# A change to a kernel

A Trainium2 kernel in raw Bass. Each change is traced through the code before it is run; then its result is given, and at the end why.

## The inputs

From the reference program:

~~~python
kernel_name = 'mk_gnn_resnorm_d4_gnn_r32_eda0b3'
~~~

The reference program's inputs, by name, type and shape:

~~~text
x: float32 [3125, 64]
src: int32 [100000]
dst: int32 [100000]
edge_attr_16: float32 [100000, 16]
edge_attr_64: float32 [100000, 64]
edge_attr_9: float32 [100000, 9]
edge_type_64: int32 [100000]
edge_weight1: float32 [100000, 1]
L0_gnn_W_l: float32 [64, 64]
L0_gnn_b_l: float32 [64]
L0_gnn_W_r: float32 [64, 64]
L0_gnn_b_r: float32 [64]
L0_gnn_W_e: float32 [16, 64]
L0_gnn_att: float32 [4, 16]
L0_gnn_bias: float32 [64]
L0_gnn_gamma: float32 [64]
L0_gnn_beta: float32 [64]
L1_gnn_Wq: float32 [64, 128]
L1_gnn_Cqk: float32 [64, 9, 128]
L1_gnn_Cv: float32 [64, 9, 128]
L1_gnn_k_w1: float32 [64, 64]
L1_gnn_k_b1: float32 [64]
L1_gnn_k_w2: float32 [64, 128]
L1_gnn_k_b2: float32 [128]
L1_gnn_v_w1: float32 [64, 64]
L1_gnn_v_b1: float32 [64]
L1_gnn_v_w2: float32 [64, 128]
L1_gnn_v_b2: float32 [128]
L1_gnn_W_out: float32 [128, 64]
L1_gnn_W_self: float32 [64, 64]
L1_gnn_gamma: float32 [64]
L1_gnn_beta: float32 [64]
L2_gnn_Wq: float32 [64, 64]
L2_gnn_bq: float32 [64]
L2_gnn_Wk: float32 [64, 64]
L2_gnn_bk: float32 [64]
L2_gnn_Wv: float32 [64, 64]
L2_gnn_bv: float32 [64]
L2_gnn_Wo: float32 [64, 64]
L2_gnn_bo: float32 [64]
L2_gnn_Wf: float32 [64, 64]
L2_gnn_bf: float32 [64]
L2_gnn_gamma: float32 [64]
L2_gnn_beta: float32 [64]
L3_gnn_basis: float32 [64, 64, 64]
L3_gnn_comp: float32 [64, 64]
L3_gnn_bias: float32 [64]
L3_gnn_res_w: float32 [64, 64]
L3_gnn_res_b: float32 [64]
L3_gnn_gamma: float32 [64]
L3_gnn_beta: float32 [64]
~~~

## The kernel

This version passes the check below. Parts that the changes do not touch are left out, as marked.

~~~python
import concourse.bass as bass
from concourse import mybir
from contextlib import ExitStack
F32 = mybir.dt.float32
I32 = mybir.dt.int32
BF16 = mybir.dt.bfloat16
F32R = mybir.dt.float32r
ALU = mybir.AluOpType
ACT = mybir.ActivationFunctionType
AX = mybir.AxisListType
NODES, EDGES, D = 3125, 100000, 64
P = 128
# ... lines 13 to 15 left out
C = 8
J = 784
NCH = J // C
EPAD = P * J
# ... lines 20 to 22 left out
HEADS = [4, 8, 4, 4]
SUMS = [68, 136, 68, 64]
ROW = [s + h for s, h in zip(SUMS, HEADS)]
# ... lines 26 to 39 left out
def graph_kernel(nc, x, dst_shifted, src, ea16, ea64t, ea9t, etype, ew, w64, we, cfix, w2, b1, b2, wout, vecs, basis,
# ... lines 41 to 51 left out
    relidx = dram("relidx", [P, J], I32)
# ... lines 53 to 56 left out
    def unique(name):
        uses[name] = uses.get(name, 0) + 1
        return name if uses[name] == 1 else f"{name}_{uses[name]}"
    top = ExitStack()
    with top:
        def sb(name, shape, dt=F32, ctx=top):
            return ctx.enter_context(nc.sbuf_tensor(unique(name), shape, dt))
# ... lines 64 to 72 left out
        SAME = sb("SAME", [P, J])
        BREAK = sb("BREAK", [P, J])
# ... lines 75 to 82 left out
        parked = top.enter_context(nc.semaphore("parked"))
# ... lines 84 to 88 left out
        def phase_semaphore(name):
            sem = nc.alloc_semaphore(unique(name))
            open_semaphores.append(sem)
            return sem
# ... lines 93 to 98 left out
        class Steps:
            def __init__(self, eng, sem, base=0):
                self.eng, self.sem, self.base, self.n = eng, sem, base, 0
            def do(self, ins):
                ins.then_inc(self.sem, 1)
                self.n += 1
                return ins
            def wait(self, back=0):
                self.eng.wait_ge(self.sem, self.base + (self.n - back))
# ... lines 108 to 118 left out
        def wait(eng, sem, value):
            if not isinstance(value, int) or value > 0:
                eng.wait_ge(sem, value)
                if eng is nc.sync and not isinstance(value, int):
                    eng.sem_inc(parked, 1)
# ... lines 124 to 129 left out
        BLANKS = J // 56
        spread_zeroed = top.enter_context(nc.semaphore("spread_zeroed"))
        carries_nulled = top.enter_context(nc.semaphore("carries_nulled"))
        segments = dst_shifted[0:EPAD].rearrange("(q s) -> q s", s=SEG)
        with ExitStack() as ctx:
            def s(name):
                return phase_semaphore(name)
            DSTX = sb("DSTX", [P, 2, J], I32, ctx)
            NEXT = sb("NEXT", [P, 2], I32, ctx)
            TYPES = sb("TYPES", [P, 2, J], I32, ctx)
            RIDX = sb("RIDX", [P, J], I32, ctx)
# ... lines 141 to 147 left out
            FB = ctx.enter_context(nc.psum_tensor(unique("FB"), [P, 512], F32))
            PR = [ctx.enter_context(nc.psum_tensor(unique(f"PR{b}"), [P, 512], F32)) for b in range(2)]
# ... lines 150 to 156 left out
            with nc.Block() as block:
                @block.sync
                def _(sp):
                    sp.dma_start(DSTX[:, 0, :], dst_shifted[1:1 + EPAD].rearrange("(p j) -> p j", j=J))\
                      .then_inc(dst_in, 16)
                    sp.dma_start(DSTX[:, 1, :], dst_shifted[0:EPAD].rearrange("(p j) -> p j", j=J))\
                      .then_inc(dst_in, 16)
                    sp.dma_start(NEXT[:, :], dst_shifted[1 + J:1 + J + EPAD].rearrange("(p j) -> p j", j=J)[:, 0:2])\
# ... lines 165 to 213 left out
                def _(v):
# ... lines 215 to 234 left out
                    st.do(nc.vector.tensor_tensor(ST[:, 5, 0:1], DSTX[:, 0, 0:1], DSTX[:, 0, J - 1:J],
# ... lines 236 to 279 left out
        def project(weights, n_out, biases, tables, keep, spread_at=None, spread_tab=spread, width=64):
            per = 512 // n_out
            units = [(k, min(per, K - k)) for k in range(0, K, per)]
            with ExitStack() as ctx:
# ... lines 284 to 287 left out
                PT = [ctx.enter_context(nc.psum_tensor(unique(f"PT{b}"), [P, 512], F32)) for b in range(2)]
                PO = [ctx.enter_context(nc.psum_tensor(unique(f"PO{b}"), [P, 512], F32)) for b in range(4)]
# ... lines 290 to 359 left out
        def project_relations():
            with ExitStack() as ctx:
# ... lines 362 to 371 left out
                PT = [ctx.enter_context(nc.psum_tensor(unique(f"PT{b}"), [P, 512], F32)) for b in range(2)]
                PO = [ctx.enter_context(nc.psum_tensor(unique(f"PO{b}"), [P, 512], F32)) for b in range(6)]
# ... lines 374 to 418 left out
                        pe.wait_ge(rel_lo, 8)
                        for u in range(K * 8):
                            k, g = u // 8, u % 8
                            if u >= 6:
                                w = u - 6
                                pe.wait_ge(act_copied if w % 2 == 0 else dve_copied, w // 2 + 1)
                            for n, w in enumerate((whi, wlo)):
                                last = nc.tensor.matmul(PO[u % 6][:, :], XT2[:, k * P:(k + 1) * P],
                                                        w[:, g * 512:(g + 1) * 512], start=(n == 0), stop=(n == 1))
                            last.then_inc(m_done, 1)
                    @block.scalar
                    def _(act):
                        for g, (k0, m) in enumerate(GROUPS):
                            act.wait_ge(t_done, g + 1)
                            nc.scalar.activation(XT[:, k0 * P:(k0 + m) * P], PT[g % 2][0:64, 0:m * P], ACT.Copy)\
                              .then_inc(t_copied, 1)
                            nc.scalar.activation(XT2[:, k0 * P:(k0 + m) * P], PT[g % 2][:, 0:m * P], ACT.Copy)\
                              .then_inc(t_copied, 1)
                        for g in range(8):
                            act.wait_ge(rel_w, g + 1)
                            nc.scalar.activation(WHI[:, :, 8 * g:8 * g + 8], by_relation(PO[g % 4]), ACT.Copy)\
                              .then_inc(rel_hi, 1)
                        for u in range(0, K * 8, 2):
                            k, g = u // 8, u % 8
                            act.wait_ge(m_done, u + 1)
                            if k >= 2 and g == 0:
                                act.wait_ge(stored[k % 2], 16 * (k // 2))
                            nc.scalar.activation(YS[k % 2][:, g * 512:(g + 1) * 512], PO[u % 6][:, :], ACT.Copy)\
                              .then_inc(act_copied, 1)
                    @block.vector
                    def _(v):
                        for g, (k0, m) in enumerate(GROUPS):
                            v.wait_ge(t_copied, 2 * g + 2)
                            lo = XT2[64:128, k0 * P:(k0 + m) * P]
                            nc.vector.tensor_tensor(lo, PT[g % 2][64:128, 0:m * P], lo.bitcast(F32),
                                                    ALU.subtract).then_inc(t_split, 1)
                        for g in range(8):
                            v.wait_ge(rel_hi, g + 1)
                            nc.vector.tensor_tensor(WLO[:, :, 8 * g:8 * g + 8], by_relation(PO[g % 4]),
                                                    WHI[:, :, 8 * g:8 * g + 8].bitcast(F32),
                                                    ALU.subtract).then_inc(rel_lo, 1)
                        for r in range(4):
                            m = min(8 * r + 8, K) - 8 * r
                            v.wait_ge(res_done, r + 1)
                            nc.vector.tensor_tensor(
                                KEEP[:, 8 * r:8 * r + m, :], PT[r % 2][:, 0:m * 64].rearrange("p (k n) -> p k n", k=m),
                                vec("res_b").unsqueeze(1).to_broadcast([P, m, 64]), ALU.add).then_inc(res_copied, 1)
                        v.wait_ge(res_copied, 4)
                        nc.vector.tensor_scalar(KEEP[:, :, :], KEEP[:, :, :], 0.0, None, ALU.max)\
                          .then_inc(res_copied, 1)
                        for u in range(1, K * 8, 2):
                            k, g = u // 8, u % 8
                            v.wait_ge(m_done, u + 1)
                            if k >= 2 and g == 1:
                                v.wait_ge(stored[k % 2], 16 * (k // 2))
                            nc.vector.tensor_copy(YS[k % 2][:, g * 512:(g + 1) * 512], PO[u % 6][:, :])\
                              .then_inc(dve_copied, 1)
                    @block.sync
                    def _(sp):
                        for a in range(2):
                            sp.dma_start(BASIS[:, 64 * a:64 * a + 64, :], basis).then_inc(basis_in, 16)
                        for k in range(K):
                            sp.wait_ge(act_copied, 4 * k + 4)
                            sp.wait_ge(dve_copied, 4 * k + 4)
                            sp.dma_start(rel_v[k, :, :], YS[k % 2][:, :]).then_inc(stored[k % 2], 16)
                        sp.wait_ge(stored[0], 16 * ((K + 1) // 2))
                        sp.wait_ge(stored[1], 16 * (K // 2))
        def row_view(tab, t):
            return tab.rearrange("(p j) f -> p j f", j=J)[:, bass.ds(t * C, C), :]
        def before(n, b):
            return n - (1 - b)
        class Edges:
            def __init__(self, ctx, layer, tables, indices):
                self.layer, self.tables, self.indices = layer, tables, indices
                self.H, self.R = HEADS[layer], SUMS[layer]
                self.FE = self.H * CH
                self.weights = self.R > self.FE
                self.running_max = layer < 2
                self.ctx = ctx
                self.N_READY = 9 if layer == 0 else 7
# ... lines 499 to 508 stand in the diff
                self.T1 = sb("T1", [P, C, self.FE], F32, ctx)
                self.idx_in, self.attr_in, self.stored = (
                    [self.sem(f"{name}{b}") for b in range(2)] for name in ("idx_in", "attr_in", "stored"))
                self.rows_in = [[self.sem(f"rows{g}_in{b}") for b in range(2)] for g in range(len(tables))]
                self.ready, self.a_steps, self.b_steps = self.sem("ready"), self.sem("a_steps"), self.sem("b_steps")
                self.args_ready, self.exps_ready = self.sem("args_ready"), self.sem("exps_ready")
                self.decays_ready, self.scanned = self.sem("decays_ready"), self.sem("scanned")
# ... lines 516 to 523 stand in the diff
                    self.raw_turned, self.held, self.expanded = (self.sem("raw_turned"), self.sem("held"),
                                                                 self.sem("expanded"))
                    self.x_steps, self.first_in = self.sem("x_steps"), self.sem("first_in")
            def sem(self, name):
# ... lines 528 to 533 stand in the diff
                fills = [(SC[1][:, :, :], 0.0), (MS[1][:, :, :], NEG), (self.BR[:, :, :], NEG)]
                fills += [(self.DEC[b][:, :, :], 0.0) for b in range(2)]
                if self.layer == 0:
                    fills += [(self.HOLD[b][:, :, :], 0.0) for b in range(2)]
                fills += [(self.OUT[b][:, :, self.R:], 0.0) for b in range(2)]
                for ap, value in fills:
                    nc.gpsimd.memset(ap, value).then_inc(self.ready, 1)
                assert len(fills) == self.N_READY, len(fills)
            def first_rows(self, pool, table):
                pool.indirect_dma_start(out=self.FIRST[:, :], out_offset=None, in_=table,
                                        in_offset=bass.IndirectOffsetOnAxis(ap=FIRST_DST[:, 0:1], axis=0))\
                    .then_inc(self.first_in, 16)
            def load_spread(self, sp, t, n, b, first):
                if not first:
                    wait(sp, self.raw_turned, t - 1)
                sp.dma_start(self.RAW[b][:, :, :], row_view(spread, t)).then_inc(self.raw_in[b], 16)
            def turn(self, act, t, n, b, first):
                wait(act, self.raw_in[b], (n + 1) * 16)
                if not first:
                    wait(act, self.expanded, t - 1)
                nc.scalar.activation(self.XI[b][:, :, 1:1 + C], self.RAW[b][:, :, :].rearrange("p j f -> p f j"),
                                     ACT.Copy).then_inc(self.raw_turned, 1)
                if self.layer == 2:
                    self.same_factors(act, t, b, first)
                else:
                    act.sem_inc(parked, 1)
                    nc.scalar.activation(self.HOLD[b][:, :, 1:1 + C],
                                         SAME[:, bass.ds(t * C, C)].unsqueeze(1).to_broadcast([P, 64, C]),
                                         ACT.Copy).then_inc(self.held, 1)
            def expand(self, v, t, n, b, first):
                st = Steps(v, self.x_steps, t)
                if first:
                    wait(v, self.first_in, 16)
# ... lines 567 to 575 stand in the diff
                    wait(v, self.held, t + 1)
                flat = lambda ap: ap.rearrange("p f j -> p (f j)")
                nc.vector.tensor_tensor_scan(flat(self.XE[b][:, :, :]), flat(self.HOLD[b][:, 0:64, :]),
                                             flat(self.XI[b][:, :, :]), 0.0, ALU.mult, ALU.add)\
                    .then_inc(self.expanded, 1)
                wait(v, self.expanded, t + 1)
            def gathers(self, pool):
                def step(t, n, b, first, last):
                    wait(pool, self.idx_in[b], (n + 1) * (16 * len(self.indices)))
                    if not first:
                        wait(pool, self.scanned, t - 1)
                    pool.sem_inc(parked, 1)
                    for c in range(C):
                        for g, (tab, _, which) in enumerate(self.tables):
                            pool.indirect_dma_start(
                                out=self.G[g][b][:, c, :], out_offset=None, in_=tab,
                                in_offset=bass.IndirectOffsetOnAxis(ap=self.IDX[which][b][:, c:c + 1], axis=0),
                            ).then_inc(self.rows_in[g][b], 16)
                chunks(pool, step)
            def load_indices(self, sp, t, n, b, first):
                if not first:
                    for g in range(len(self.tables)):
                        wait(sp, self.rows_in[g][b], n * (16 * C))
                for name, source in self.indices.items():
                    sp.dma_start(self.IDX[name][b][:, :], source[:, bass.ds(t * C, C)])\
                      .then_inc(self.idx_in[b], 16)
            def maxima(self, v, st, t, n, b, first):
                nc_v, H = nc.vector, self.H
                st.do(nc_v.tensor_copy(self.LG[:, :, 0:1], MS[1 - b][:, 0:H, C:C + 1]))
                st.wait()
                if not first:
                    wait(v, self.copied_out, (t - 1) * 2)
                flat = lambda ap: ap.rearrange("p h j -> p (h j)")
                st.then(nc_v.tensor_tensor_scan(flat(MS[b][:, 0:H, :]), flat(self.BR[:, :, :]),
                                                flat(self.LG[:, :, :]), 0.0, ALU.add, ALU.max))
                if not first:
                    wait(v, self.exps_ready, t)
                st.do(nc_v.tensor_tensor(self.ARG[:, 0, :, :], MS[b][:, 0:H, 0:C], MS[b][:, 0:H, 1:1 + C],
                                         ALU.subtract))
                st.then(nc_v.tensor_tensor(self.ARG[:, 1, :, :], self.LG[:, :, 1:1 + C], MS[b][:, 0:H, 1:1 + C],
                                           ALU.subtract))
                nc_v.tensor_tensor(self.ARG[:, 0, :, :], self.ARG[:, 0, :, :], self.BR[:, :, 1:1 + C], ALU.add)\
                    .then_inc(self.args_ready, 1)
            def breaks(self, st, t):
                st.do(nc.vector.tensor_scalar(self.BR[:, :, 1:1 + C],
                                              BREAK[:, bass.ds(t * C, C)].unsqueeze(1)
                                              .to_broadcast([P, self.H, C]), 1.0, None, ALU.mult))
            def sums(self, v, t, n, b, first, rows, weight=None):
                H, FE, R = self.H, self.FE, self.R
                st = Steps(v, self.b_steps, t * (3 if self.weights else 2))
                wait(v, self.decays_ready, (t + 1) * self.n_decays())
                if self.layer == 2:
                    wait(v, self.exps_ready, t + 1)
                if weight is None:
                    w = self.EX[b][:, 1, :, :].unsqueeze(2).to_broadcast([P, H, CH, C])
                    st.do(nc.vector.tensor_tensor(
                        self.MSG[:, 0:FE, 1:1 + C].rearrange("p (h c) j -> p h c j", c=CH),
                        rows.rearrange("p j (h c) -> p h c j", c=CH), w, ALU.mult))
                    st.do(nc.vector.tensor_copy(self.MSG[:, FE:R, 1:1 + C], self.EX[b][:, 1, :, :]))
                else:
                    st.do(nc.vector.tensor_tensor(self.MSG[:, :, 1:1 + C], rows.rearrange("p j f -> p f j"),
                                                  weight.unsqueeze(1).to_broadcast([P, FE, C]), ALU.mult))
                st.do(nc.vector.tensor_copy(self.MSG[:, :, 0:1], SC[1 - b][:, 0:R, C:C + 1]))
                st.wait()
                if not first:
                    wait(v, self.copied_out, (t - 1) * self.n_copies())
                flat = lambda ap: ap.rearrange("p r j -> p (r j)")
                nc.vector.tensor_tensor_scan(flat(SC[b][:, 0:R, :]), flat(self.DEC[b][:, :, :]),
                                             flat(self.MSG[:, :, :]), 0.0, ALU.mult, ALU.add)\
                    .then_inc(self.scanned, 1)
                wait(v, self.scanned, t + 1)
            def n_decays(self):
                return 2 if self.running_max else 1
            def n_copies(self):
                return 2 if self.running_max else 1
            def factors(self, act, t, n, b, first):
                H, FE, R = self.H, self.FE, self.R
                if self.layer != 3:
                    wait(act, self.args_ready, t + 1)
                if not first:
                    wait(act, self.scanned, t - 1)
                if self.running_max:
                    nc.scalar.activation(self.EX[b][:, :, :, :], self.ARG[:, :, :, :], ACT.Exp)\
                      .then_inc(self.exps_ready, 1)
                    wait(act, self.exps_ready, t + 1)
                    decay = self.EX[b][:, 0, :, :]
                    nc.scalar.activation(self.DEC[b][:, 0:FE, 1:1 + C].rearrange("p (h c) j -> p h c j", c=CH),
                                         decay.unsqueeze(2).to_broadcast([P, H, CH, C]), ACT.Copy)\
                      .then_inc(self.decays_ready, 1)
                    nc.scalar.activation(self.DEC[b][:, FE:R, 1:1 + C], decay, ACT.Copy)\
                      .then_inc(self.decays_ready, 1)
                    return
                if self.layer == 2:
                    nc.scalar.activation(self.EX[b][:, 1, :, :], self.ARG[:, 1, :, :], ACT.Exp)\
# ... lines 670 to 672 left out
            def same_factors(self, act, t, b, first):
# ... lines 674 to 676 left out
                nc.scalar.activation(self.DEC[b][:, :, 1:1 + C],
                                     SAME[:, bass.ds(t * C, C)].unsqueeze(1).to_broadcast([P, self.R, C]),
                                     ACT.Copy)\
                  .then_inc(self.decays_ready, 1)
            def store_rows(self, act, t, n, b, early):
                R, H = self.R, self.H
# ... lines 683 to 685 left out
                nc.scalar.activation(self.OUT[b][:, :, 0:R], SC[b][:, 0:R, 1:1 + C].rearrange("p r j -> p j r"),
                                     ACT.Copy).then_inc(self.copied_out, 1)
                if self.running_max:
                    nc.scalar.activation(self.OUT[b][:, :, R:R + H],
                                         MS[b][:, 0:H, 1:1 + C].rearrange("p r j -> p j r"), ACT.Copy)\
                      .then_inc(self.copied_out, 1)
                wait(act, self.copied_out, (t + 1) * self.n_copies())
                act.dma_start(row_view(scan_tabs[self.layer], t), self.OUT[b][:, :, :])\
# ... lines 694 to 697 left out
        def edges_0(src_ap):
            with ExitStack() as ctx:
                e = Edges(ctx, 0, [(xl_tab, 64, "src")], {"src": src_ap})
                ATTR = e.pair("ATTR", [P, C, 16])
                ATTR_T = sb("ATTR_T", [P, P], F32, ctx)
                WE8 = sb("WE8", [P, C, 64], F32, ctx)
                EAT = e.pair("EAT", [P, 512])
                HT = e.pair("HT", [P, 2, 512])
                WKV = e.pair("WKV", [P, C, 256])
# ... lines 707 to 713 left out
                attr_t, attr_c, projected, we_in, cleared = (e.sem("attr_t"), e.sem("attr_c"), e.sem("projected"),
                                                             e.sem("we_in"), e.sem("cleared"))
                proj_used = e.sem("proj_used")
                w_in, w2_blank, b2_steps, b2_in = e.sem("w_in"), e.sem("w2_blank"), e.sem("b2_steps"), e.sem("b2_in")
                ZQ = sb("ZQ", [P, C, 128], F32, ctx)
                zq_ready, spread_q_zeroed = e.sem("zq_ready"), e.sem("spread_q_zeroed")
                eat_in, wkv_stored = ([e.sem(f"{name}{b}") for b in range(2)] for name in ("eat_in", "wkv_stored"))
                hidden, rectified, wkv_done, wkv_out = (e.sem("hidden"), e.sem("rectified"), e.sem("wkv_done"),
                                                        e.sem("wkv_out"))
                with nc.Block() as block:
# ... lines 724 to 851 left out
                    def _(v):
# ... lines 853 to 861 left out
                        def logits(t, n, b, first):
                            T, LG = e.T1, e.LG
                            st = Steps(v, e.a_steps, t * 9)
                            wait(v, e.rows_in[0][b], (n + 1) * (16 * C))
                            st.then(nc.vector.tensor_tensor(T[:, :, :], e.G[0][b][:, :, :],
                                                            e.XE[b][:, :, 1:1 + C].rearrange("p f j -> p j f"),
                                                            ALU.add))
                            wait(v, projected, t + 1)
                            nc.vector.tensor_tensor(T[:, :, :], T[:, :, :],
                                                    PROJ[:, :].rearrange("p (j f) -> p j f", j=C),
                                                    ALU.add).then_inc(proj_used, 1)
                            wait(v, proj_used, t + 1)
                            st.then(nc.vector.scalar_tensor_tensor(out=T[:, :, :], in0=T[:, :, :], scalar=0.2,
                                                                   in1=T[:, :, :], op0=ALU.mult, op1=ALU.max))
                            st.then(nc.vector.tensor_tensor(T[:, :, :], T[:, :, :],
                                                            vec("att").unsqueeze(1).to_broadcast([P, C, 64]),
                                                            ALU.mult))
                            if not first:
                                wait(v, e.args_ready, t)
                            e.breaks(st, t)
                            st.do(nc.vector.tensor_reduce(LG[:, :, 1:1 + C].rearrange("p h j -> p j h"),
                                                          T[:, :, :].rearrange("p j (h c) -> p j h c", c=CH),
                                                          AX.X, ALU.add))
                            e.maxima(v, st, t, n, b, first)
                            assert st.n == 9, st.n
                        def step(t, n, b, first, last):
                            e.expand(v, t, n, b, first)
                            logits(t, n, b, first)
                            e.sums(v, t, n, b, first, e.G[0][b][:, :, :])
                        chunks(v, step)
        def edges_2(src_ap):
            with ExitStack() as ctx:
                e = Edges(ctx, 2, [(kv_tab, 128, "src")], {"src": src_ap})
                with nc.Block() as block:
                    @block.sync
                    def _(sp):
                        def step(t, n, b, first, last):
                            e.load_indices(sp, t, n, b, first)
                            e.load_spread(sp, t, n, b, first)
                        chunks(sp, step)
                    @block.gpsimd
                    def _(pool):
                        e.constants()
                        e.first_rows(pool, q2_tab)
                        e.gathers(pool)
                    @block.scalar
                    def _(act):
                        wait(act, e.ready, e.N_READY)
                        def step(t, n, b, first, last):
                            if first:
                                e.turn(act, t, n, b, True)
                            e.factors(act, t, n, b, first)
                            if not last:
                                e.turn(act, t + 1, n + b, 1 - b, False)
                            e.store_rows(act, t, n, b, first)
                        chunks(act, step)
                        e.drain_stores(act)
                    @block.vector
                    def _(v):
                        wait(v, e.ready, e.N_READY)
                        def scores(t, n, b, first):
                            st = Steps(v, e.a_steps, t * 3)
                            wait(v, e.rows_in[0][b], (n + 1) * (16 * C))
                            st.then(nc.vector.tensor_tensor(e.T1[:, :, :], e.G[0][b][:, :, 0:64],
                                                            e.XE[b][:, :, 1:1 + C].rearrange("p f j -> p j f"),
                                                            ALU.mult))
                            st.then(nc.vector.tensor_reduce(e.LG[:, :, 0:C].rearrange("p h j -> p j h"),
                                                            e.T1[:, :, :].rearrange("p j (h c) -> p j h c", c=CH),
                                                            AX.X, ALU.add))
                            st.then(nc.vector.tensor_scalar(e.LG[:, :, 0:C], e.LG[:, :, 0:C], 1.0 / D ** 0.5, -5.0,
                                                            ALU.mult, ALU.max))
                            if not first:
                                wait(v, e.exps_ready, t)
                            nc.vector.tensor_scalar(e.ARG[:, 1, :, :], e.LG[:, :, 0:C], 5.0, None, ALU.min)\
                              .then_inc(e.args_ready, 1)
                        def step(t, n, b, first, last):
                            e.expand(v, t, n, b, first)
                            scores(t, n, b, first)
                            e.sums(v, t, n, b, first, e.G[0][b][:, :, 64:128])
                        chunks(v, step)
# ... lines 942 to 953 stand in the diff
                        e.constants()
                        e.gathers(pool)
                    @block.scalar
                    def _(act):
                        wait(act, e.ready, e.N_READY)
                        def step(t, n, b, first, last):
                            e.factors(act, t, n, b, first)
                            e.store_rows(act, t, n, b, first)
                        chunks(act, step)
                        e.drain_stores(act)
                    @block.vector
# ... lines 965 to 970 stand in the diff
                        chunks(v, step)
        def edges_1(src_ap):
            with ExitStack() as ctx:
                e = Edges(ctx, 1, [(x1_tab, 128, "src")], {"src": src_ap})
                WKV = e.pair("WKV", [P, C, 256])
                Q = e.pair("Q", [P, C, 128])
                FIRST_Q = sb("FIRST_Q", [P, 128], F32, ctx)
                SRC = sb("SRC", [P, J], I32, ctx)
                HERE = e.pair("HERE", [P, C], I32)
                SAME_HERE = e.pair("SAME_HERE", [P, C])
                SHB, XF = e.pair("SHB", [P, 5, C * P]), e.pair("XF", [P, 5, C * P])
                RW = e.pair("RW", [P, C, 256])
                CF = sb("CF", [P, 5, 256], F32, ctx)
                XT = ctx.enter_context(nc.psum_tensor(unique("XT"), [P, C * P], F32))
                COLS = [e.bank(f"COLS{i}") for i in range(4)]
                turned, made = e.sem("turned"), e.sem("made")
                sh_in = [e.sem(f"sh_in{b}") for b in range(2)]
                col_done, col_used = e.sem("col_done"), e.sem("col_used")
                wkv_in, q_in = ([e.sem(f"{name}{b}") for b in range(2)] for name in ("wkv_in", "q_in"))
                first_q_in, q_steps, q_expanded = e.sem("first_q_in"), e.sem("q_steps"), e.sem("q_expanded")
                w_in, cleared = e.sem("w_in"), e.sem("cleared")
                src_in, here = e.sem("src_in"), e.sem("here")
                asked, weighted = e.sem("asked"), e.sem("weighted")
                with nc.Block() as block:
                    @block.sync
                    def _(sp):
                        sp.dma_start(SRC[:, :], src_ap).then_inc(src_in, 16)
                        for ap, source in ((CF[:, 0:4, :], cfix[0:512, :].rearrange("(k p) n -> p k n", p=P)),
                                           (CF[0:64, 4, :], cfix[512:576, :])):
                            sp.dma_start(ap, source).then_inc(w_in, 16)
                        def step(t, n, b, first, last):
                            if not first:
                                wait(sp, made, t * 2 - 2)
                            sp.dma_start(SHB[b][0:64, :, :].rearrange("p k n -> p (k n)"),
                                         ea9t[bass.ds(t, 1), 0, :].to_broadcast([64, 5 * C * P]))\
                              .then_inc(sh_in[b], 16)
                            sp.dma_start(SHB[b][64:128, 0:4, :].rearrange("p k n -> p (k n)"),
                                         ea9t[bass.ds(t, 1), 1, 0:4 * C * P].to_broadcast([64, 4 * C * P]))\
                              .then_inc(sh_in[b], 16)
                            if not first:
                                wait(sp, col_used, t * 4 - 4)
                            sp.dma_start(WKV[b][:, :, :], row_view(wkv_tab, t)).then_inc(wkv_in[b], 16)
                            if not first:
                                wait(sp, q_expanded, t)
                                wait(sp, asked, t - 1)
                            sp.dma_start(Q[b][:, :, :], row_view(spread_q, t)).then_inc(q_in[b], 16)
                        chunks(sp, step)
                    @block.gpsimd
                    def _(pool):
                        e.constants()
                        pool.indirect_dma_start(out=FIRST_Q[:, :], out_offset=None, in_=q1_tab,
                                                in_offset=bass.IndirectOffsetOnAxis(ap=FIRST_DST[:, 0:1], axis=0))\
                            .then_inc(first_q_in, 16)
                        wait(pool, src_in, 16)
                        def messages(t, n, b):
                            wait(pool, e.exps_ready, t + 1)
                            wait(pool, col_used, t * 4 + 4)
                            wait(pool, e.scanned, t)
                            nc.gpsimd.tensor_tensor(
                                e.MSG[:, 0:128, 1:1 + C].rearrange("p (h c) j -> p h c j", c=CH),
                                RW[b][:, :, 128:256].rearrange("p j (h c) -> p h c j", c=CH),
                                e.EX[b][:, 1, :, :].unsqueeze(2).to_broadcast([P, 8, CH, C]), ALU.mult)\
                              .then_inc(weighted, 1)
                        def step(t, n, b, first, last):
                            if not first:
                                wait(pool, e.rows_in[0][b], n * (16 * C))
                                wait(pool, q_expanded, t - 1)
                            nc.gpsimd.tensor_copy(HERE[b][:, :], SRC[:, bass.ds(t * C, C)]).then_inc(here, 1)
                            nc.gpsimd.tensor_copy(SAME_HERE[b][:, :], SAME[:, bass.ds(t * C, C)]).then_inc(here, 1)
                            wait(pool, here, t * 2 + 2)
                            if not first:
                                wait(pool, turned, t - 1)
                            pool.sem_inc(parked, 1)
                            for col in range(C):
                                if col == 4 and (not isinstance(t, int) or t >= 4):
                                    messages(t - 4, n - 2, b)
                                pool.indirect_dma_start(
                                    out=e.G[0][b][:, col, :], out_offset=None, in_=x1_tab,
                                    in_offset=bass.IndirectOffsetOnAxis(ap=HERE[b][:, col:col + 1], axis=0),
                                ).then_inc(e.rows_in[0][b], 16)
# ... lines 1051 to 1102 left out
                    def _(v):
# ... lines 1104 to 1155 left out
                        def sums(t, n, b, first):
# ... lines 1157 to 1159 left out
                            st.do(nc.vector.tensor_copy(e.MSG[:, 128:136, 1:1 + C], e.EX[b][:, 1, :, :]))
                            st.do(nc.vector.tensor_copy(e.MSG[:, :, 0:1], SC[1 - b][:, :, C:C + 1]))
# ... lines 1162 to 1166 left out
                            nc.vector.tensor_tensor_scan(flat(SC[b][:, :, :]), flat(e.DEC[b][:, :, :]),
                                                         flat(e.MSG[:, :, :]), 0.0, ALU.mult, ALU.add)\
# ... lines 1169 to 1194 left out
        def finish_layer(layer):
            H, R, WD = HEADS[layer], SUMS[layer], ROW[layer]
            FE = H * CH
            has_weights = R > FE
            groups = H // 4
            GR = 64 + 4 * has_weights
            with ExitStack() as ctx:
                def s(name):
                    return phase_semaphore(name)
                def bank(name):
                    return ctx.enter_context(nc.psum_tensor(unique(name), [P, 512], F32))
                GN = sb("GN", [P, K, WD], F32, ctx)
                GC = sb("GC", [P, K, WD], F32, ctx)
                MX = sb("MX", [P, K, H], F32, ctx)
# ... lines 1209 to 1229 left out
                tab = carry_tabs[layer]
                project_agg = layer in (1, 2)
                units = GROUPS
                N = slice(0, NP)
                with nc.Block() as block:
                    @block.gpsimd
                    def _(pool):
                        for k in range(K):
                            pool.indirect_dma_start(
                                out=GN[N, k, :], out_offset=None, in_=scan_tabs[layer],
# ... lines 1240 to 1249 left out
                    def _(sp):
                        sp.wait_ge(carried, 16)
                        sp.dma_start(GC[:, :, :], tab.rearrange("(p k) f -> p k f", k=K)).then_inc(carry_in, 16)
                        if layer == 3:
# ... lines 1254 to 1257 left out
                    def _(pe):
# ... lines 1259 to 1267 left out
                        if project_agg:
                            weights = WO_T[:, :] if layer == 1 else wcol("Wo")
# ... lines 1270 to 1286 left out
                        if layer != 2:
# ... lines 1288 to 1292 left out
                    def _(act):
# ... lines 1294 to 1297 left out
                        nc.scalar.activation(GN[N, :, R:WD], GN[N, :, R:WD], ACT.Exp).then_inc(merge_exp, 1)
                        nc.scalar.activation(GC[N, :, R:WD], GC[N, :, R:WD], ACT.Exp).then_inc(merge_exp, 1)
# ... lines 1300 to 1306 left out
                        if layer != 2:
                            act.wait_ge(bn_var, 1)
                            nc.scalar.activation(SM[:, 3, :], SM[:, 3, :], ACT.Sqrt).then_inc(bn_sd, 1)
                        if layer == 0:
                            act.wait_ge(gelu_in, 1)
                            nc.scalar.activation(Y[N, :, :], Y[N, :, :], ACT.Gelu).then_inc(gelu_out, 1)
                        for n in range(2 if layer == 2 else 1):
# ... lines 1314 to 1316 left out
                    def _(v):
# ... lines 1318 to 1320 left out
                        for g in range(groups):
# ... lines 1322 to 1325 left out
                            if layer < 2:
# ... lines 1327 to 1358 left out
                            nv.tensor_copy(CROW[:, R + 4 * g:R + 4 * g + 4], CB[:, P:P + 64:CH])\
# ... lines 1360 to 1362 left out
                        st.then(tt(MX[N, :, :], GN[N, :, R:WD], GC[N, :, R:WD], ALU.max))
                        st.then(tt(GN[N, :, R:WD], GN[N, :, R:WD], MX[N, :, :], ALU.subtract))
                        tt(GC[N, :, R:WD], GC[N, :, R:WD], MX[N, :, :], ALU.subtract).then_inc(merge_arg, 1)
                        v.wait_ge(merge_exp, 2)
                        for G in (GN, GC):
                            fac = G[N, :, R:WD]
                            st.do(tt(G[N, :, 0:FE].rearrange("p k (h c) -> p k h c", c=CH),
                                     G[N, :, 0:FE].rearrange("p k (h c) -> p k h c", c=CH),
                                     fac.unsqueeze(3).to_broadcast([NP, K, H, CH]), ALU.mult))
                            if has_weights:
                                st.do(tt(G[N, :, FE:R], G[N, :, FE:R], fac, ALU.mult))
                        st.wait()
                        st.then(tt(GN[N, :, 0:R], GN[N, :, 0:R], GC[N, :, 0:R], ALU.add))
                        st.then(tt(GN[N, :, 0:R], GN[N, :, 0:R],
                                   HAS[N, :].unsqueeze(2).to_broadcast([NP, K, R]), ALU.mult))
                        if has_weights:
                            st.then(nv.tensor_scalar(GN[N, :, FE:R], GN[N, :, FE:R], 1.0 if layer == 2 else 1e-16,
                                                     None, ALU.add))
                            st.then(nv.reciprocal(MX[N, :, :], GN[N, :, FE:R]))
                            agg = GN[N, :, 0:FE].rearrange("p k (h c) -> p k h c", c=CH)
                            st.then(tt(agg, agg, MX[N, :, :].unsqueeze(3).to_broadcast([NP, K, H, CH]), ALU.mult))
                        if project_agg:
# ... lines 1385 to 1391 left out
                            if layer == 2:
                                st.then(tt(Y[N, :, :], Y[N, :, :], over_nodes(vec("bo")), ALU.add))
                        elif layer == 0:
# ... lines 1395 to 1411 left out
                        if layer == 2:
# ... lines 1413 to 1417 left out
                        else:
# ... lines 1419 to 1431 left out
                            st.then(tt(SM[:, 5, :], SM[:, 4, :], vec(f"gamma{layer}"), ALU.mult))
                            st.then(tt(Y[N, :, :], Y[N, :, :], over_nodes(SM[:, 5, :]), ALU.mult))
                            st.then(tt(Y[N, :, :], Y[N, :, :], over_nodes(vec(f"beta{layer}")), ALU.add))
                        if layer == 0:
# ... lines 1436 to 1438 left out
                        rs = layer_norm(Y[N, :, :], 2 if layer == 2 else 1)
# ... lines 1440 to 1471 left out
def kernel(**inputs):
# ... lines 1473 to 1477 left out
    def padded(v, rows):
        return np.concatenate([v, np.zeros((rows - v.shape[0],) + v.shape[1:], v.dtype)])
# ... lines 1480 to 1483 left out
    arrays = {
        "x": padded(a["x"], NPAD),
        "dst_shifted": np.concatenate([np.full(1, -1, np.int32), dst, np.full(EPAD - EDGES + J, NODES, np.int32)]),
        "src": padded(a["src"].astype(np.int32), EPAD).reshape(P, J),
# ... lines 1488 to 1492 left out
        "etype": padded(a["edge_type_64"].astype(np.int32), EPAD).reshape(P, J),
        "ew": padded(a["edge_weight1"], EPAD).reshape(P, J),
# ... lines 1495 to 1516 left out
~~~

## The check

Each version is built for the chip and then run in the instruction-level simulator with its race detector on. The run must end, and the outputs must be finite and agree with the reference within bounds. A version can fail by a data race, a semaphore race, a deadlock, NaN or inf, wrong values, a read of memory that it has not written, or a refusal by the build. The simulator fills memory that was never written with NaN and refuses most reads of bytes that still belong to an earlier tile.

## Change 1, to the kernel above

~~~diff
--- before.py
+++ after.py
@@ -499,10 +499,11 @@
                 H, R = self.H, self.R
                 self.IDX = {n: self.pair(f"IDX_{n}", [P, C], I32) for n in indices}
                 self.G = [self.pair(f"G{g}", [P, C, w]) for g, (_, w, _) in enumerate(tables)]
-                self.MSG = sb("MSG", [P, R, 1 + C], F32, ctx)
+                self.MSG = (self.wide("MSG", R) if layer > 1 else sb("MSG", [P, R, 1 + C], F32, ctx))
                 self.DEC = self.pair("DEC", [P, R, 1 + C])
                 self.OUT = self.pair("OUT", [P, C, R + H])
-                self.EX = self.pair("EX", [P, 2, H, C])
+                if layer != 2:
+                    self.EX = self.pair("EX", [P, 2, H, C])
                 self.ARG = sb("ARG", [P, 2, H, C], F32, ctx)
                 self.LG = sb("LG", [P, H, 1 + C], F32, ctx)
                 self.BR = sb("BR", [P, H, 1 + C], F32, ctx)
@@ -516,8 +517,15 @@
                 self.copied_out = self.sem("copied_out")
                 if layer in (0, 2):
                     self.RAW = self.pair("RAW", [P, C, 64])
-                    self.XI = self.pair("XI", [P, 64, 1 + C])
-                    self.XE = self.pair("XE", [P, 64, 1 + C])
+                    if layer == 0:
+                        self.XI = self.pair("XI", [P, 64, 1 + C])
+                        self.XE = self.pair("XE", [P, 64, 1 + C])
+                    else:
+                        self.XI = [self.wide(f"XI{b}", 64) for b in range(2)]
+                        rows_and_factors = ctx.enter_context(nc.psum_tensor(unique("XE"), [P, 1024], F32))
+                        self.XE = [rows_and_factors[:, 0:64 * (1 + C)].rearrange("p (f j) -> p f j", j=1 + C)] * 2
+                        self.EX = [rows_and_factors[:, 640 + 64 * b:704 + 64 * b]
+                                   .rearrange("p (a h j) -> p a h j", a=2, h=H) for b in range(2)]
                     self.HOLD = self.pair("HOLD", [P, 64, 1 + C]) if layer == 0 else self.DEC
                     self.FIRST = sb("FIRST", [P, 64], F32, ctx)
                     self.raw_in = [self.sem(f"raw_in{b}") for b in range(2)]
@@ -528,6 +536,9 @@
                 return phase_semaphore(name)
             def pair(self, name, shape, dt=F32):
                 return [sb(f"{name}{b}", shape, dt, self.ctx) for b in range(2)]
+            def wide(self, name, rows):
+                two_banks = self.ctx.enter_context(nc.psum_tensor(unique(name), [P, 1024], F32))
+                return two_banks[:, 0:rows * (1 + C)].rearrange("p (r j) -> p r j", j=1 + C)
             def bank(self, name):
                 return self.ctx.enter_context(nc.psum_tensor(unique(name), [P, 512], F32))
             def constants(self):
@@ -567,9 +578,9 @@
                     before_ = self.FIRST[:, :].unsqueeze(2)
                 else:
                     before_ = self.XE[1 - b][:, :, C:C + 1]
+                wait(v, self.raw_turned, t + 1)
                 st.do(nc.vector.tensor_copy(self.XI[b][:, :, 0:1], before_))
                 st.wait()
-                wait(v, self.raw_turned, t + 1)
                 if self.layer == 2:
                     wait(v, self.decays_ready, t + 1)
                 else:
@@ -942,12 +953,13 @@
         def edges_3():
             with ExitStack() as ctx:
                 e = Edges(ctx, 3, [(rel_tab, 64, "rel")], {"rel": relidx})
-                EW = sb("EW", [P, J], F32, ctx)
-                ew_in = e.sem("ew_in")
+                EW_IN = sb("EW_IN", [P, J], F32, ctx)
+                EW = ctx.enter_context(nc.psum_tensor(unique("EW"), [P, 1024], F32))
+                ew_in, ew_turned = e.sem("ew_in"), e.sem("ew_turned")
                 with nc.Block() as block:
                     @block.sync
                     def _(sp):
-                        sp.dma_start(EW[:, :], ew).then_inc(ew_in, 16)
+                        sp.dma_start(EW_IN[:, :], ew).then_inc(ew_in, 16)
                         chunks(sp, lambda t, n, b, first, last: e.load_indices(sp, t, n, b, first))
                     @block.gpsimd
                     def _(pool):
@@ -965,6 +977,10 @@
                     def _(v):
                         wait(v, e.ready, e.N_READY)
                         wait(v, ew_in, 16)
+                        for a in (0, 512):
+                            nc.vector.tensor_copy(EW[:, a:min(a + 512, J)], EW_IN[:, a:min(a + 512, J)])\
+                              .then_inc(ew_turned, 1)
+                        wait(v, ew_turned, 2)
                         def step(t, n, b, first, last):
                             wait(v, e.rows_in[0][b], (n + 1) * (16 * C))
                             e.sums(v, t, n, b, first, e.G[0][b][:, :, :], EW[:, bass.ds(t * C, C)])
~~~

### Trace

1. The hunks, in order.
- Hunk 1: `MSG` moves to PSUM through `wide` for layers 2 and 3 (R = 68 and 64). `EX` stays an SBUF pair except in layer 2.
- Hunk 2: in layer 2, `XI[0]` and `XI[1]` become two-bank PSUM tensors. `XE[0]` and `XE[1]` become one view, columns 0:576 of `rows_and_factors`. `EX[b]` becomes columns 640+64b:704+64b of the same tensor.
- Hunk 3: helper `wide`, a [P, 1024] fp32 PSUM tensor viewed as [P, rows, 9].
- Hunk 4: in `expand`, the wait on `raw_turned` moves ahead of the copy into `XI[b][:, :, 0:1]` (layers 0 and 2).
- Hunks 5 and 6: in `edges_3`, `ew` lands in SBUF `EW_IN`; VectorE copies it in two pieces to PSUM `EW`; new semaphore `ew_turned`.

2. Space. A bank holds 512 fp32, so each [P, 1024] tensor takes 2 banks. Layer 2: MSG 2 + XI 4 + `rows_and_factors` 2 = 8 of 8; the printed `edges_2` allocates no other bank. Layer 3: MSG 2 + EW 2 = 4. Widths: 68·9 = 612, 64·9 = 576, J = 784, all within 1024. `EX[b]` has 64 columns = 2·4·8. Whether lines left out hold a PSUM tensor at top level is not visible; the printed phases allocate theirs in their own `ctx`, and `project_relations` takes 2 + 6 = 8.

3. Bank map of `rows_and_factors`. Call columns 0:512 bank A and 512:1024 bank B. `XE` covers 0:576, so rows f = 56 (columns 504 to 512, in part) to 63 lie in bank B. `EX[0]` is 640:704 and `EX[1]` is 704:768, both in bank B. The bytes are disjoint from `XE`, but the bank and all four quadrants are shared.

4. Operand legality. The Trainium skill, page "PSUM — Partial Sum Buffer", states that GpSimd and DMA cannot touch PSUM, that engine writes must be 4-byte, and that a VectorE instruction takes at most one tensor input from PSUM.
- Scan in `expand`: `HOLD` (= `DEC`, SBUF) and `XI` (PSUM): one.
- `scores`: `G` (SBUF) and `XE` (PSUM): one.
- `sums`, layer 2: `rows` (SBUF) and `EX` (PSUM): one. The scan reads `DEC` (SBUF) and `MSG` (PSUM): one.
- `sums`, layer 3: `rows` (SBUF) and `EW` (PSUM): one.
- The `fills` list names SC, MS, BR, DEC, HOLD, OUT; none moved. DMAs target RAW, FIRST, G, IDX, EW_IN, all SBUF. All writes are fp32.
No operand breaks these rules.

5. Aliased `XE`. At t = 0 the copy reads `FIRST`. At t ≥ 1 it reads `XE[1 - b][:, :, C:C + 1]`, written by scan t−1, closed by `wait(v, self.expanded, t + 1)` of the previous trip. `st.wait()` then precedes scan t, which overwrites the view. The read of `XE` in `scores` t−1 is finished by its `st.then`. All users are on VectorE, so one buffer suffices.

6. `XI[b]` between engines. ScalarE writes columns 1:9 in `turn`; VectorE writes column 0 only after `wait(v, self.raw_turned, t + 1)`, which is why hunk 4 moved it. The next ScalarE write to the same `XI[b]`, turn t+2, waits `expanded` ≥ t+1, the scan that read it. Turn t+1 writes the other tensor. Could the earlier wait deadlock? Turn t is issued after `factors` t−1, needing `args_ready` ≥ t and `expanded` ≥ t−1, both raised by VectorE before `expand` t. No cycle.

7. Bank B between engines, layer 2. ScalarE touches it once per trip: `activation(self.EX[b][:, 1, :, :], self.ARG[:, 1, :, :], ACT.Exp)`, after `wait(act, self.args_ready, t + 1)` and `wait(act, self.scanned, t - 1)`. Which VectorE accesses to bank B can overlap it?
- Before: the copy from `XE`, scan t and the `XE` read in `scores` t each complete (`st.wait()`, `expanded`, `st.then`) before the `tensor_scalar` that raises `args_ready` to t+1. The `EX[1-b]` reads in `sums` t−1 completed at `st.wait()` ahead of its scan.
- After: `sums` t begins with `wait(v, self.decays_ready, ...)` and `wait(v, self.exps_ready, t + 1)`. No VectorE instruction lies between the `args_ready` increment and these waits. The next bank B access, the read of `EX[b]`, follows the second wait.
- Trip 0: Exp after `args_ready` = 1, VectorE held until `exps_ready` = 1. Trip 1: 2 and 2. Trip 97: 98 and 98.
The increment on the Exp sits on line 670, left out; the printed waits for `exps_ready` already depend on it. The Exp therefore runs while VectorE is parked, and the shared bank is never used by both at once.

8. `MSG` in PSUM. Layer 2: VectorE writes `0:FE, 1:9`, `FE:R, 1:9` and column 0, which fills all 612 columns before the scan. Layer 3: FE = 4·16 = 64 = R, so the multiply and the carry copy fill 576 columns. The only printed GpSimd write to `MSG` is in `edges_1`, where `layer > 1` is false and `MSG` stays in SBUF. The multiply in layer 2 reads bank B and writes MSG banks, one engine. The next trip's writes follow `wait(v, self.scanned, t + 1)`.

9. Unwritten bytes. `EX[b][:, 0]` is never written in layer 2; its printed reads are under `running_max`, false for layer 2. `XI[b]` is complete after the turn and the carry copy. Columns 576:640 are never read.

10. `EW`. The copies cover 0:512 and 512:784, after `wait(v, ew_in, 16)`; `wait(v, ew_turned, 2)` is the final count and precedes the first read. Chunk slices are t·8 to t·8+8: t = 63 gives 504:512, t = 64 gives 512:520, t = 97 gives 776:784. All are written, and none straddles a bank. The register-held offset is on a read, fp32 aligned. Only VectorE uses `EW`.

11. Multi-bank operands. `MSG`, `XI` and `XE` views cross column 512 within one instruction. The Trainium skill, page "Advanced Engine Details and Errata", states that trn2 can read several banks in one instruction, and "SBUF — State Buffer" records VectorE and ScalarE PSUM writes running on into the next bank of the partition. The one-bank limit is stated for matmul output, and no matmul targets these tensors. How the builder treats a bank-crossing view, the Trainium skill does not say.

12. Layer 0 with hunk 4. `XI` is still SBUF; the wait only moves earlier, with the same value t+1 and the same count in `x_steps` (one `st.do` per trip).

13. Weighing. No fault follows from the printed lines. Space is exactly full in layer 2, every VectorE instruction has at most one PSUM input, and nothing in PSUM is reached by GpSimd or DMA. The riskiest new access is the ScalarE Exp into `EX[b]`, in the bank that holds the tail of `XE`; it is closed by `wait(act, self.args_ready, t + 1)` on one side and `wait(v, self.exps_ready, t + 1)` on the other. The residual risks are a refusal of the bank-crossing views or of the full PSUM, and a bank conflict from lines left out. The version is expected to pass.

Verdict before the run: it passes the check (chance of passing: 80 in 100).

### Result

The version passed the check. It also gave the right result on a Trainium2 chip.

## Why change 1 passed

A near version failed with a data race:

~~~text
PsumBankConflict: PSUM bank conflict (core 0): DVE WRITE(XI0_2) and the earlier Activation WRITE(XI0_2) both use PSUM bank 2, partitions 0-31, and nothing orders them: the earlier instruction is Activation instruction #2099 and engine DVE is only synchronized with Activation instructions through #2098.
Prior Instruction I-4721 : ACT Activation wait:S[raw_in0_2]>=16 out=[dt.float32@XI0_2_set+1:[[1024, 128], [9, 64], [1, 8]]] in=[dt.float32@RAW0_2_set:[[512, 128], [1, 64], [64, 8]], 0, 1, 0] func=ActivationFunctionType.Copy  update:S[raw_turned_2]++1
[cut]
~~~

From that version to this one:

~~~diff
--- before.py
+++ after.py
@@ -579,7 +579,7 @@
                 else:
                     before_ = self.XE[1 - b][:, :, C:C + 1]
+                wait(v, self.raw_turned, t + 1)
                 st.do(nc.vector.tensor_copy(self.XI[b][:, :, 0:1], before_))
                 st.wait()
-                wait(v, self.raw_turned, t + 1)
                 if self.layer == 2:
                     wait(v, self.decays_ready, t + 1)
~~~

The change moves `XI[b]` from SBUF to PSUM in layer 2. Two engines write it each trip: ScalarE columns `1:1 + C` in `turn`, VectorE column `0:1` in `expand`. In SBUF these bytes were disjoint, so the carry copy needed no order against the turn. In PSUM both writes share a bank and quadrant. The Trainium skill, page "PSUM — Partial Sum Buffer", gives the rule: two engines on one bank and quadrant collide even at disjoint columns, so the guard goes by bank.

The line that keeps it right is `wait(v, self.raw_turned, t + 1)`, placed ahead of `tensor_copy(self.XI[b][:, :, 0:1], before_)`. The near version leaves it behind the copy, and its message names this pair: a DVE write to `XI0_2` against Activation I-4721, which copies `RAW0_2` into `XI0_2` at offset 1 and increments `raw_turned_2`, both in bank 2, partitions 0-31. Message and skill page agree; by that page a colliding write is mostly dropped (near version on a chip: not run).

The other shared bank holds the tail of `XE` and both `EX[b]`. There `wait(act, self.args_ready, t + 1)` and `wait(v, self.exps_ready, t + 1)` keep the Exp apart from VectorE.

The trace in hindsight. The forecast was right. Step 6 decided it: it tied the moved `raw_turned` wait to the two writers of `XI[b]`, the pair that the near version's message names. Step 13 ranked the Exp into `EX[b]` as riskiest instead; step 7 closed that bank correctly. Step 7 rested on a left-out line for the Exp's increment, step 2 on left-out allocations, and step 11 left the builder's treatment open. The result settles these: the build accepted 8 of 8 banks and the bank-crossing views, and the chip run gave the right result.

To carry over. When a tile that two engines write at disjoint columns moves from SBUF to PSUM, list every access per bank and quadrant, and check that a semaphore wait stands before the second engine's access, not only before the final read.
